# A change to a kernel

A Trainium2 kernel in raw Bass. Each change is traced through the code before it is run; then its result is given, and at the end why.

## The inputs

From the reference program:

~~~python
kernel_name = 'mk_gnn_resnorm_d2_gnn_r8_2a0757'
~~~

The reference program's inputs, by name, type and shape:

~~~text
x: float32 [12500, 128]
src: int32 [200000]
dst: int32 [200000]
edge_attr_128: float32 [200000, 128]
L0_gnn_W_l: float32 [128, 128]
L0_gnn_W_r: float32 [128, 128]
L0_gnn_att: float32 [4, 32]
L0_gnn_bias: float32 [128]
L0_gnn_ln_gamma: float32 [128]
L0_gnn_ln_beta: float32 [128]
L1_gnn_W1: float32 [128, 128]
L1_gnn_b1: float32 [128]
L1_gnn_W2: float32 [128, 128]
L1_gnn_b2: float32 [128]
~~~

## The kernel

This version passes the check below. Parts that the changes do not touch are left out, as marked.

~~~python
from contextlib import ExitStack
import concourse.bass as bass
from concourse import mybir
F32 = mybir.dt.float32
I32 = mybir.dt.int32
ALU = mybir.AluOpType
ACT = mybir.ActivationFunctionType
AX = mybir.AxisListType
P = 128
D = 128
H = 4
C = D // H
T = 8
G = P * T
U = 4
UP = 10
R = 5
HC = C + 1
WC = H * HC + H
NA = 48
# ... lines 21 to 25 left out
EXTRA = 0
LAST = 2
REAL = 12500
# ... lines 29 to 35 stand in the diff
    def __add__(self, n):
        return Group(self.j, self.c + n, self.u)
    def times(self, a, b=0):
        return a * self.c + b if self.j is None else self.j * (self.u * a) + (a * self.c + b)
    def use(self, a, b, ring=U):
        at = a * (self.c // ring) + b
        return at if self.j is None else self.j * (a * (self.u // ring)) + at
    def at_least(self, n):
        return self.j is not None or self.c >= n
def node_loop(eng, pairs, stages):
    def steps(j, numbers):
        for c in numbers:
            for stage, lag in stages:
                if j is not None or 0 <= c - lag < pairs:
                    stage(Group(j, c - lag, UP))
    steps(None, range(UP))
    with eng.Fori(0, pairs // UP - 1) as j:
        steps(j, range(UP, 2 * UP))
    steps(None, range(pairs, pairs + max(lag for _, lag in stages)))
def sweep(eng, groups, step, ends=None, layer=0, back=1):
# ... lines 56 to 67 left out
def walk(eng, tag, groups, step, back, extra=0, wants=()):
# ... lines 69 to 95 left out
def wait_alone(eng, waits, sem, value):
    eng.wait_ge(sem, value)
    eng.sem_inc(waits, 1)
class Chain:
    def __init__(self, eng, sem):
        self.eng, self.sem, self.base, self.n = eng, sem, 0, 0
    def at(self, base, n=0):
        self.base, self.n = base, n
    def mark(self, ins):
        self.n += 1
        ins.then_inc(self.sem, 1)
    def link(self, ins):
        self.mark(ins)
        self.eng.wait_ge(self.sem, self.base + self.n)
def build(nc, a, out, edges, groups, blocks):
    nodes, real = blocks * P, REAL
    pairs = blocks // 2
# ... lines 113 to 120 left out
    with ctx:
# ... lines 122 to 126 left out
        xr_table = nc.dram_tensor("xr_table", (nodes + P, D), F32, kind="Internal").ap()
        sums_table = nc.dram_tensor("sums_table", (nodes + P, WC), F32, kind="Internal").ap()
        e_table = nc.dram_tensor("e_table", (nodes, H), F32, kind="Internal").ap()
# ... lines 130 to 135 left out
        node_id = sb("node_id", [P, blocks])
# ... lines 137 to 139 left out
        att_col = sb("att_col", [P, 1])
        att_heads = sb("att_heads", [P, NA])
# ... lines 142 to 148 left out
        ends_i = sb("ends_i", [1, 2 * groups], I32)
        firsts = sb("firsts", [P, groups])
        first_f = sb("first_f", [1, groups])
        ones = sb("ones", [1, P])
        spans = sb("spans", [1, 2 * groups], I32)
        starts = sb("starts", [1, groups + EXTRA + 2], I32)
        spots = groups // U + LAST
        homes = sb("homes", [1, spots + 2], I32)
        xr = sb("xr", [P, blocks + 1, D])
        sums = sb("sums", [P, blocks, WC])
        e_self = sb("e_self", [P, blocks, H])
        src_idx = [sb(f"src_idx{s}", [P, T], I32) for s in range(U)]
        dst_near = [sb(f"dst_near{s}", [P, T + 2], I32) for s in range(U)]
        dst_row = [sb(f"dst_row{s}", [P, G + T], I32) for s in range(U)]
# ... lines 163 to 167 left out
        prod = sb("prod", [P, T, D])
        wmsg = [sb(f"wmsg{s}", [P, T, WC]) for s in range(2)]
        win = sb("win", [P, WC])
        dst_big, dst_rel = [sb(f"dst_big{s}", [P, T + 2]) for s in range(2)], sb("dst_rel", [P, T])
# ... lines 172 to 178 left out
        r_exp, first_node = sb("r_exp", [P, H]), sb("first_node", [P, U])
# ... lines 180 to 198 left out
        firsts_bank = pA[0][:, 0:groups]
# ... lines 200 to 202 left out
        def S(name):
            if name not in sems:
                sems[name] = nc.alloc_semaphore(name)
            return sems[name]
        def end_phase(*kept):
            ending = [n for n in sems if n not in kept]
            nc.clear_and_free_semaphores([sems[n] for n in ending])
            nc.all_engine_barrier()
            for n in ending:
                del sems[n]
# ... lines 213 to 216 left out
        xr_rows = xr_table[0:nodes, :].rearrange("(q p b) d -> p q (b d)", b=2, p=P)
# ... lines 218 to 227 left out
        ring_c = (slots(node_of[0]) + slots(node_of[1]))[0:R]
        ring_d = (slots(dst_row[0]) + slots(dst_row[1]))[0:R]
        ring_e = (slots(dst_row[2]) + slots(dst_row[3]))[0:R]
        def split(t):
            return t[:, :, :].rearrange("p (q b) k -> p q b k", b=2)
        xr_pair, e_self_pair, sums_pair = split(xr[:, 0:blocks, :]), split(e_self), split(sums)
        xr_of = xr[:, 0:blocks, :].rearrange("p (q b) d -> p q (b d)", b=2)
        def heads_of(t):
            return t.rearrange("p b (h c) -> p b h c", h=H)
        def two(t):
            return t[:, :].unsqueeze(1).to_broadcast([P, 2, D])
        with nc.Block() as block:
            @block.sync
            def _(sp):
                for t, n in ((w_lr[:, 0:D], "W_l"), (w_lr[:, DW:DW + D], "W_r")):
                    sp.dma_start(t, a[n]).then_inc(S("products_in"), 16)
                def load(q):
                    if q.at_least(2 * R):
                        sp.wait_ge(S("x_taken"), q.times(1, 1 - 2 * R))
                    s = q.c % (2 * R)
# ... lines 248 to 262 stand in the diff
                pool.memset(ident[:, :], 0.0).then_inc(S("ident0"), 1)
                pool.wait_ge(S("ident0"), 1)
                pool.affine_select(out=ident[:, :], in_=ident[:, :], compare_op=ALU.not_equal, fill=1.0,
                                   base=0, pattern=[[-1, P]], channel_multiplier=1).then_inc(S("ident_ready"), 1)
# ... lines 267 to 272 stand in the diff
                    pool.tensor_tensor(e_of, e_of, ring_w[q.c % R][:, :, D:DW], ALU.add).then_inc(S("e_made"), 1)
                node_loop(pool, pairs, [(add_linear, 0)])
            @block.tensor
            def _(pe):
                pe.wait_ge(S("ident_ready"), 1)
                def across(q):
                    pe.wait_ge(S(f"x_in{q.c % (2 * R)}"), q.use(16, 16, 2 * R))
                    if q.at_least(2):
                        pe.wait_ge(S("xT_ready"), q.times(1, -1))
                    for b in range(2):
                        ins = pe.transpose((pT1, pT2)[q.c % 2][:, b * P:(b + 1) * P], ring_x[q.c % (2 * R)][:, b, :],
                                           ident[:, :])
                    ins.then_inc(S("x_taken"), 1)
                def product(q):
                    pe.wait_ge(S("xT_ready"), q.times(1, 1))
                    if not q.at_least(1):
                        pe.wait_ge(S("products_in"), 32)
                        pe.wait_ge(S("linear_ready"), 1)
                    if q.at_least(2):
                        pe.wait_ge(S("xr_ready"), q.times(1, -1))
                        pe.wait_ge(S("self_added"), q.times(1, -1))
                    for b in range(2):
# ... lines 295 to 303 stand in the diff
                act.dma_start(att_col[:, :], a["att"].rearrange("(p o) -> p o", o=1)).then_inc(S("att_in"), 16)
                act.preload_act_table_set("natural_log_exp_and_others")
                act.wait_ge(S("eps_made"), 1)
                act.activation(warm[:, :], eps[:, :], ACT.Copy).then_inc(S("act_ready"), 1)
                ends = a["dst"][1:1 + groups * G].rearrange("(o g e) -> o g e", o=1, e=G)
                end_of = ends_i[:, :].rearrange("o (g k) -> o g k", k=2)
# ... lines 310 to 317 stand in the diff
                    n = min(P, nodes - first)
                    act.dma_start(x1_table[first:first + n, :], win[0:n, 0:D]).then_inc(S("pad_out"), 16)
                def copy_xT(q):
                    act.wait_ge(S("x_taken"), q.times(1, 1))
                    pT = (pT1, pT2)[q.c % 2]
                    act.activation(ring_a[q.c % R], pT[:, 0:2 * P].rearrange("p (b n) -> p b n", b=2), ACT.Copy)\
                       .then_inc(S("xT_ready"), 1)
                def copy_out(q):
                    s = q.c % R
                    act.wait_ge(S("lr_ready"), q.times(1, 1))
                    if q.at_least(R):
                        act.wait_ge(S(f"xl_out{s}"), q.use(16, 0, R))
                        act.wait_ge(S("e_made"), q.times(1, 1 - R))
# ... lines 331 to 333 left out
                node_loop(act, pairs, [(copy_xT, 0), (copy_out, 1)])
                act.wait_ge(S("act_ready"), 1)
                act.wait_ge(S("pad_out"), 16 + 16 * -(-(nodes - real) // P))
            @block.vector
            def _(v):
                done = 0
                def link(ins):
                    nonlocal done
                    done += 1
                    ins.then_inc(S("node_chain"), 1)
                    v.wait_ge(S("node_chain"), done)
                v.memset(eps[:, :], EPS).then_inc(S("eps_made"), 1)
                v.memset(win[:, :], 0.0).then_inc(S("zeros_ready"), 1)
                v.wait_ge(S("att_in"), 32)
                v.wait_ge(S("products_in"), 32)
                att_part = relu_h[0][:, 0, :]
                link(v.tensor_tensor(att_part, w_lr[:, 0:D], att[:, :], ALU.mult))
                link(v.tensor_reduce(w_lr[:, D:DW], att_part.rearrange("p (h c) -> p h c", h=H), AX.X, ALU.add))
                link(v.tensor_scalar(w_lr[:, D:DW], w_lr[:, D:DW], GAT_SLOPE, None, ALU.mult))
                v.sem_inc(S("linear_ready"), 1)
                link(v.tensor_scalar(att[:, :], att[:, :], 1.0 - GAT_SLOPE, None, ALU.mult))
# ... lines 355 to 360 left out
                v.memset(carry_b[:, :], -BIG)
                v.wait_ge(S("iota_ready"), 2)
# ... lines 363 to 402 stand in the diff
                    v.wait_ge(S("xr_ready"), n)
                    r = lr_bank[q.c % 2][:, :, DW:DW + D]
                    v.tensor_tensor(h_self, ring_w[q.c % R][:, :, 0:D], r, ALU.add).then_inc(S("self_added"), 1)
                    v.wait_ge(S("self_added"), n)
                    v.scalar_tensor_tensor(h_self, h_self, 0.0, two(att), ALU.max, ALU.mult).then_inc(S("self_weighed"), 1)
                def sum_self(q):
                    v.wait_ge(S("self_weighed"), q.times(1, 1))
# ... lines 410 to 419 stand in the diff
            if "xl" in tables:
                for s in range(R):
                    eng.wait_ge(S(f"xl_out{s}"), 16 * (pairs // R))
# ... lines 423 to 431 left out
        def sums_of(k0, k1):
            return msets[:, k0:k1, at_sums:at_sums + 2 * WC].rearrange("p f (b k) -> p f b k", b=2)
# ... lines 434 to 473 left out
        def load_sums(act, start, k, landed):
            act.dma_start(piece(k, at_sums, 2 * WC), at_rows(sums_table, act, start, WC)).then_inc(S(landed), 16)
# ... lines 476 to 522 left out
        def variances(v, k0, k1, tag, n):
# ... lines 524 to 531 left out
            v.tensor_scalar(st[:, :, :, 8], st[:, :, :, 7], EPS, None, ALU.add).then_inc(S(f"{tag}_var_eps"), 1)
# ... lines 533 to 535 left out
        def refine(v, k0, k1, tag, n):
# ... lines 537 to 539 left out
            v.tensor_tensor(square, guess, guess, ALU.mult).then_inc(S(f"{tag}_square"), 1)
            v.wait_ge(S(f"{tag}_square"), n)
            v.scalar_tensor_tensor(square, square, -0.5, st[:, :, :, 8], ALU.mult, ALU.mult).then_inc(S(f"{tag}_error"), 1)
            v.wait_ge(S(f"{tag}_error"), n)
            v.scalar_tensor_tensor(guess, square, 1.5, guess, ALU.add, ALU.mult).then_inc(S(f"{tag}_root"), 1)
# ... lines 545 to 551 left out
            sp.dma_start(dst_near[s][:, 0:n + 2], bass.AP(a["dst"].tensor, g.times(G), [[n, P], [1, n + 2]]))\
              .then_inc(S(f"near_in0{s}"), 16)
            sp.dma_start(dst_row[s][:, 0:n * P + 2], bass.AP(a["dst"].tensor, g.times(G), [[0, P], [1, n * P + 2]]))\
              .then_inc(S(f"row_in0{s}"), 16)
        def load_sources(sp, g):
            s, n = g.c % U, tiles(g)
            sp.wait_ge(S("src_taken0"), g.times(1, 2))
            sp.dma_start(src_idx[s][:, 0:n], bass.AP(a["src"].tensor, g.times(G), [[n, P], [1, n]]))\
              .then_inc(S(f"src_in0{s}"), 16)
        with nc.Block() as block:
            @block.sync
            def _(sp):
                base, n, n_more, home = (sp.alloc_register(r) for r in ("sp_base", "sp_n", "sp_n_more", "sp_home"))
                sp.reg_mov(n_more, 0)
                def window(first):
                    rows_at = sp.snap(first, min_val=0, max_val=nodes - 1)
                    return bass.AP(xr_table.tensor, rows_at * D, [[D, P], [1, D]])
                def step(g, near):
                    if g.j is None and g.c >= groups:
                        return
                    if merge_phase(g) == 3:
                        m = merge_of(g)
                        sp.load([home], homes[0:1, bass.ds(m.times(1), 1)])
                        wait_alone(sp, sp_waits, S("e_out"), 16)
                        wait_alone(sp, sp_waits, S("m_residual"), m.times(1, 1))
                        load_rows(sp, home, 0, "m_rows_in")
                    s = g.c % U
# ... lines 579 to 584 stand in the diff
                    def further():
                        sp.reg_add(base, base, P)
                        sp.reg_add(n_more, n_more, 1)
# ... lines 588 to 595 stand in the diff
                for k in range(LAST):
                    load_rows(sp, last_homes[k], 1 + k, "last_rows_in")
                for s in range(BACK):
                    sp.wait_ge(S(f"rows_free0{s}"), groups // U + 1)
                    sp.dma_start(src_idx[s][:, :], bass.AP(a["src"].tensor, s * G, [[T, P], [1, T]]))\
                      .then_inc(S(f"src_in1{s}"), 16)
            @block.gpsimd
            def _(pool):
                tables_stored(pool, ("xl",))
                def gather(s, n):
                    for t in range(n):
                        pool.indirect_dma_start(rows[s][:, t, 0:DW], None, xl_table[:, :],
                                                bass.IndirectOffsetOnAxis(ap=src_idx[s][:, t:t + 1], axis=0))\
                            .then_inc(S(f"gathered0{s}"), 16)
                with pool.Fori(0, groups // U - 1) as j:
                    for s in range(U):
                        wait_alone(pool, pool_waits, S(f"src_in0{s}"), j * 16 + 16)
                        wait_alone(pool, pool_waits, S(f"rows_free0{s}"), j + 1)
                        gather(s, T)
                for s in range(U):
                    wait_alone(pool, pool_waits, S(f"src_in0{s}"), 16 * (groups // U))
# ... lines 617 to 619 left out
            def _(pe):
# ... lines 621 to 625 left out
                pe.sem_inc(S("xr_more_used"), 1)
                pe.sem_inc(S("node_more_used"), 1)
                pe.sem_inc(S("edge_more_used"), 1)
                pe.sem_inc(S("m_residual"), 1)
# ... lines 630 to 637 left out
                def targets(g, span):
# ... lines 639 to 643 left out
                    def further():
# ... lines 645 to 650 left out
                        pe.sem_inc(S("node_more_used"), 1)
# ... lines 652 to 669 left out
                def sum_up(g, span):
# ... lines 671 to 677 left out
                    def further():
# ... lines 679 to 682 left out
                        pe.sem_inc(S("summed"), 1)
# ... lines 684 to 704 left out
                def step(g, near):
# ... lines 706 to 728 left out
                    if g.at_least(1):
# ... lines 730 to 732 left out
                    if not g.at_least(1):
                        turn_pens(g + 1).then_inc(S("first_turned"), 1)
                    if g.at_least(1):
# ... lines 736 to 738 left out
                sweep(pe, groups, step, spans)
            @block.scalar
            def _(act):
                n, n_win, n_out, node = (act.alloc_register(r) for r in ("act_n", "act_n_win", "act_n_out", "act_node"))
                act.reg_mov(n_win, 0)
                act.reg_mov(n_out, 0)
# ... lines 745 to 758 stand in the diff
                def next_home(m):
                    act.load([home], homes[0:1, bass.ds(m.times(1, 1), 1)])
                def merge_exp(m, k0, k1):
# ... lines 762 to 766 left out
                def merge_out(m, k, start):
                    act.wait_ge(S("m_b_offset"), m.times(1, 1))
                    act.wait_ge(S("x1_out"), m.times(16, 16))
# ... lines 770 to 778 stand in the diff
                        act.wait_ge(S("h_ready"), g.times(2, half + 1))
                        act.activation(relu_h[0][:, k:to, :], ph[0][:, k:to, :], ACT.Relu, scale=1.0 - GAT_SLOPE)\
                           .then_inc(S("relu_ready"), 1)
# ... lines 782 to 784 left out
                def keep(g, span, between):
                    def visit(k):
# ... lines 787 to 789 left out
                        act.wait_ge(S("win_out"), count(n_out))
                        act.activation(win[:, :], pA[k][:, 0:WC], ACT.Copy).then_inc(S("win_ready"), 1)
                        if k == 0 and not (g.j is None and g.c + 2 >= groups):
# ... lines 793 to 796 left out
                        at = act.snap(node, min_val=0, max_val=nodes - 1)
                        act.dma_start(bass.AP(sums_table.tensor, at * WC, [[WC, P], [1, WC]]), win[:, :])\
                           .then_inc(S("win_out"), 16)
# ... lines 800 to 812 left out
                def enlarge(g):
                    act.wait_ge(S(f"near_in0{g.c % U}"), g.use(16, 16))
                    n = tiles(g) + 2
                    act.activation(dst_big[g.c % 2][:, 0:n], dst_near[g.c % U][:, 0:n], ACT.Copy, scale=BIG).then_inc(S("big_made"), 1)
# ... lines 817 to 829 left out
                def step(g, near):
# ... lines 831 to 843 left out
                    if not (g.j is None and g.c + 1 >= groups):
# ... lines 845 to 847 left out
                    def exp_now():
                        if not (g.j is None and g.c >= groups):
# ... lines 850 to 856 left out
                    if g.at_least(1):
                        keep(g + -1, near(g + -1), exp_now)
                    else:
# ... lines 860 to 865 stand in the diff
                    if merge_phase(g) == 4:
                        merge_out(merge_of(g), 0, home)
                        next_home(merge_of(g))
                sweep(act, groups, step, spans)
                last_homes = act_last[:] = [act.alloc_register(f"act_home{k}") for k in range(LAST)]
                act.load(last_homes, homes[0:1, spots - LAST:spots])
                act.reg_add(n_out, n_out, 16)
                wait_alone(act, act_waits, S("win_out"), count(n_out))
# ... lines 874 to 876 left out
            def _(v):
# ... lines 878 to 882 left out
                for s in range(U):
                    v.sem_inc(S(f"rows_free0{s}"), 1)
                v.sem_inc(S("dst_taken0"), U)
                v.sem_inc(S("src_taken0"), U)
# ... lines 887 to 896 stand in the diff
                    first, to = first_node[:, s:s + 1], tiles(g) * P
                    ids = dst_row[s][:, 1:1 + to].rearrange("n (p t) -> n p t", t=tiles(g))
                    def further():
# ... lines 900 to 902 left out
                        v.tensor_scalar(first, first, float(P), None, ALU.add).then_inc(S("more_chain"), 1)
                        v.wait_ge(S("more_chain"), count(n_hide))
                        v.tensor_scalar(in_tiles(node_more, tiles(g)), ids, first, None, ALU.is_equal).then_inc(S("node_more_made"), 1)
# ... lines 906 to 908 left out
                    v.tensor_tensor(last_node[:, s:s + 1], first, dst_row[s][:, to:to + 1], ALU.is_equal)
                def pens_of(g):
                    return step_pen if tiles(g) == T else last_step_pen
                def prepare(g):
                    big, n = dst_big[g.c % 2], tiles(g)
                    v.wait_ge(S("big_made"), g.times(1, 1))
                    v.tensor_tensor(by_head(pens_of(g), n)[:, :, 1:n], big[:, 1:n].unsqueeze(1).to_broadcast([P, H, n - 1]),
                                    big[:, 2:n + 1].unsqueeze(1).to_broadcast([P, H, n - 1]), ALU.subtract)\
# ... lines 917 to 921 left out
                def maxima(g):
# ... lines 923 to 926 left out
                    v.tensor_tensor(by_head(logit, n), by_head(products, n), linear, ALU.add).then_inc(S("logits_made"), 1)
# ... lines 928 to 930 left out
                    v.tensor_tensor_scan(run[:, 0:H * n][:, ::-1], pens[:, :0:-1], fwd[:, 0:H * n][:, ::-1], -BIG,
                                         ALU.add, ALU.max).then_inc(S("run_ready"), 1)
                def weigh(g):
# ... lines 934 to 936 left out
                    v.tensor_tensor(heads[:, :, :, 0:C], rows[s][:, 0:n, 0:D].rearrange("p t (h c) -> p t h c", h=H),
                                    weights[:, :, 0:n].rearrange("p h t -> p t h").unsqueeze(3).to_broadcast([P, n, H, C]), ALU.mult)\
                     .then_inc(S(f"rows_free0{s}"), 1)
                def carry(g):
                    if g.at_least(1):
# ... lines 942 to 944 left out
                        v.tensor_tensor(by(carried), by(pick), r_exp[0:1, :].unsqueeze(2).to_broadcast([1, H, HC]),
                                        ALU.mult).then_inc(S("carried_made"), 1)
                        v.wait_ge(S("carried_made"), g.times(1, 1))
                        v.tensor_tensor(first_message, first_message, carried[:, 0:H * HC], ALU.add)
                def across(g):
# ... lines 950 to 952 left out
                    v.tensor_tensor_scan(carry_f[:, 1:P + 1], row_pen[:, 0, :], pT1[0:H, 0:P], carry_f[:, 0:1],
                                         ALU.add, ALU.max)
                    v.tensor_tensor_scan(carry_b[:, P - 1::-1], row_pen[:, 1, ::-1], pT1[0:H, 2 * P - 1:P - 1:-1],
# ... lines 956 to 962 stand in the diff
                                                        near_row.unsqueeze(1).to_broadcast([P, n_of, P]), ALU.is_equal)
                    def further():
# ... lines 965 to 968 left out
                        v.tensor_scalar(dst_rel[:, 0:n_of], dst_rel[:, 0:n_of], -float(P), None, ALU.add)\
# ... lines 970 to 973 left out
                def shift(g):
# ... lines 975 to 978 left out
                    v.tensor_tensor(from_fn, back[:, 0:H].unsqueeze(2).to_broadcast([P, H, n]),
                                    pen_first[g.c % 2][:, 0:n].unsqueeze(1).to_broadcast([P, H, n]), ALU.add)
                    soft.link(v.tensor_tensor(from_bn, back[:, H:2 * H].unsqueeze(2).to_broadcast([P, H, n]),
                                              pen_last[g.c % 2][:, 0:n].unsqueeze(1).to_broadcast([P, H, n]), ALU.add))
# ... lines 983 to 1015 left out
                def clear_neighbours(m):
                    n = (blocks + 1) * P - m.c * clear if m.j is None else clear
                    v.tensor_copy(neigh_t[:, bass.ds(m.times(clear), min(n, clear))], zero[:, :].to_broadcast([P, min(n, clear)]))
                def step(g, near):
                    last = g + -1
                    more = not (g.j is None and g.c >= groups)
# ... lines 1022 to 1028 stand in the diff
                    if not (g.j is None and g.c + 1 >= groups):
                        further_one_hots(g + 1, near(g + 1))
                    if g.at_least(1):
# ... lines 1032 to 1034 left out
                    if not (g.j is None and g.c + 2 >= groups):
                        first_of(g + 2)
                    if g.at_least(1):
                        edge_one_hot(last, near(last))
                    if not (g.j is None and g.c + 1 >= groups):
# ... lines 1040 to 1075 left out
        with nc.Block() as block:
# ... lines 1077 to 1085 left out
            def _(act):
# ... lines 1087 to 1092 left out
                for f in range(LAST):
                    wait_alone(act, act_waits, S("last_made"), 1 + f)
                    wait_alone(act, act_waits, S("x1_out"), 16 * (spots - LAST + 1 + f))
                    act.dma_start(at_rows(x1_table, act, act_last[f], D), piece(1 + f, at_out)).then_inc(S("x1_out"), 16)
                wait_alone(act, act_waits, S("x1_out"), 16 * spots + 16)
                n64 = act.alloc_register("act_n64")
                act.reg_mov(n64, 64)
                def rest_scales(start, n, n16):
# ... lines 1101 to 1104 left out
                    act.sem_inc(S("rest_ready"), 1)
# ... lines 1106 to 1118 left out
            def _(v):
# ... lines 1120 to 1154 left out
                def rest_steps(start, n, n16):
                    links = [0]
                    def link(ins):
                        links[0] += 1
                        ins.then_inc(S(f"rest_link{links[0]}"), 1)
                        wait_alone(v, v_waits, S(f"rest_link{links[0]}"), n())
                    wait_alone(v, v_waits, S("rest_ready"), n())
                    link(weights_in(v, 0, 1, link))
                    v.sem_inc(S("rest_exp_in"), 1)
# ... lines 1164 to 1196 left out
        with nc.Block() as block:
            @block.sync
            def _(sp):
                sp.dma_start(dst_all[:, 0:groups - 1, :], bass.AP(a["dst"].tensor, 1, [[T, P], [G, groups - 1], [1, T]]))\
                  .then_inc(S("dsts_in"), 16)
                sp.dma_start(dst_all[:, groups - 1, 0:tiles_of_last],
                             bass.AP(a["dst"].tensor, 1 + (groups - 1) * G, [[tiles_of_last, P], [1, tiles_of_last]]))\
# ... lines 1204 to 1207 left out
                def load(g):
                    s, n = g.c % U, tiles(g)
                    sp.wait_ge(S("neigh_summed"), g.times(1, 1))
                    if g.at_least(BACK):
                        sp.dma_start(src_idx[s][:, 0:n], bass.AP(a["src"].tensor, g.times(G), [[n, P], [1, n]]))\
                          .then_inc(S(f"src_in1{s}"), 16)
                    for p, parts, w in [(0, P, T)] if n == T else shares_of_last:
                        src = bass.AP(a["edge_attr"].tensor, g.times(G * D, p * n * D), [[n * D, parts], [1, w * D]])
                        sp.dma_start(attr[s][p:p + parts, 0:w, :].rearrange("p t d -> p (t d)"), src).then_inc(S(f"attr_in{s}"), 16)
# ... lines 1217 to 1244 left out
            def _(pe):
                n, n_sum = pe.alloc_register("pe1_n"), pe.alloc_register("pe1_n_sum")
                pe.reg_mov(n_sum, 0)
                pe.sem_inc(S("neigh_summed"), U)
# ... lines 1249 to 1254 left out
                pe.sem_inc(S("x1_used"), U)
                pe.sem_inc(S("z_made"), 2)
# ... lines 1257 to 1301 left out
            def _(act):
                act.sem_inc(S("normed"), 1)
                act.sem_inc(S("rows_out"), 32)
# ... lines 1305 to 1335 left out
                act.sem_inc(S("left_done"), 1)
                def finish_left(start, n, n16):
# ... lines 1338 to 1347 left out
                    act.sem_inc(S("left_done"), 1)
                left_over(act, "act1l", finish_left, left, P)
            @block.vector
            def _(v):
# ... lines 1352 to 1354 left out
                v.sem_inc(S("added"), U)
                v.sem_inc(S("hT_made"), 1)
                v.sem_inc(S("act_made"), 1)
# ... lines 1358 to 1361 left out
                v.tensor_tensor(rel_all[:, groups - 1, 0:tiles_of_last], dst_all[:, groups - 1, 0:tiles_of_last],
                                firsts[:, groups - 1:groups].to_broadcast([P, tiles_of_last]), ALU.subtract).then_inc(S("rel_made"), 1)
# ... lines 1364 to 1374 left out
                def mark_further(g, span):
                    def further():
                        v.reg_add(n_sum, n_sum, 1)
                        v.reg_add(at, at, P)
                        v.tensor_scalar(rel_more[:, 0:tiles(g)], rel_more[:, 0:tiles(g)], -float(P), None, ALU.add).then_inc(S("rel_more"), 1)
# ... lines 1380 to 1382 left out
                        v.tensor_tensor(nodes_from(at), nodes_from(at), more_bank, ALU.add).then_inc(S("more_added"), 1)
# ... lines 1384 to 1388 left out
                def add(g, span):
# ... lines 1390 to 1393 left out
                def hidden(of, start, ready):
                    v.scalar_tensor_tensor(of, across_bank, 2.0, nodes_from(start), ALU.mult, ALU.add).then_inc(S(ready), 1)
                def leaky_of(of, ready):
                    v.scalar_tensor_tensor(of, of, MLP_SLOPE, z_bank, ALU.mult, ALU.max).then_inc(S(ready), 1)
# ... lines 1398 to 1448 left out
def kernel(**inputs):
# ... lines 1450 to 1453 left out
    src, dst = np.asarray(inputs["src"]), np.asarray(inputs["dst"])
    n, edges = x.shape[0], src.shape[0]
    blocks = -(-(n + 1) // (2 * UP * P)) * 2 * UP
    groups = -(-edges // (U * G)) * U
# ... lines 1458 to 1477 left out
~~~

## The check

Each version is built for the chip and then run in the instruction-level simulator with its race detector on. The run must end, and the outputs must be finite and agree with the reference within bounds. A version can fail by a data race, a semaphore race, a deadlock, NaN or inf, wrong values, a read of memory that it has not written, or a refusal by the build. The simulator fills memory that was never written with NaN and refuses most reads of bytes that still belong to an earlier tile.

## Change 1, to the kernel above

~~~diff
--- before.py
+++ after.py
@@ -29,7 +29,7 @@
 SPAN = 2 * P
 LAG = 1
 BACK = 3
-AHEAD = 1
+AHEAD = 2
 class Group:
     def __init__(self, j, c, u=U):
         self.j, self.c, self.u = j, c, u
@@ -248,15 +248,15 @@
                     sp.dma_start(ring_x[s], x_pair[q.times(1)]).then_inc(S(f"x_in{s}"), 16)
                 def store(q):
                     s = q.c % R
+                    if q.j is None and q.c < AHEAD:
+                        sp.dma_start(src_idx[q.c][:, :], bass.AP(a["src"].tensor, q.c * G, [[T, P], [1, T]]))\
+                          .then_inc(S(f"src_in0{q.c}"), 16)
                     sp.wait_ge(S("xl_ready"), q.times(1, 1))
                     sp.dma_start(xl_pair[q.times(1)], ring_w[s]).then_inc(S(f"xl_out{s}"), 16)
-                    if s == R - 1:
+                    if s == R - 1 and q.c % UP < R:
                         sp.wait_ge(S("xr_ready"), q.times(1, 1))
                         sp.dma_start(xr_rows[:, bass.ds(q.times(1, 1 - R), R), :], xr_of[:, bass.ds(q.times(1, 1 - R), R), :])\
                           .then_inc(S("xr_out"), 16)
-                for g in range(AHEAD):
-                    sp.dma_start(src_idx[g][:, :], bass.AP(a["src"].tensor, g * G, [[T, P], [1, T]]))\
-                      .then_inc(S(f"src_in0{g}"), 16)
                 node_loop(sp, pairs, [(load, 0), (store, 7)])
             @block.gpsimd
             def _(pool):
@@ -267,6 +267,26 @@
                 pool.iota(iota_i[:, :], pattern=[[1, P]], base=0, channel_multiplier=0).then_inc(S("iota_ready"), 1)
                 pool.iota(ids_i[:, :], pattern=[[P, blocks]], base=0, channel_multiplier=1)\
                     .then_inc(S("iota_ready"), 1)
+                link = Chain(pool, S("const_chain")).link
+                pool.wait_ge(S("ends_in"), 32)
+                ends_f, behind = (prod[:, :, :].rearrange("p t d -> p (t d)")[0:1, k:k + n] for k, n in ((0, 2 * groups), (512, groups - 1)))
+                firsts_f, lasts_f = (ends_f.rearrange("o (g k) -> o g k", k=2)[:, :, k] for k in range(2))
+                pool.memset(ones[:, :], 1.0)
+                link(pool.tensor_copy(ends_f[:, 0:2 * groups - 1], ends_i[:, 0:2 * groups - 1]))
+                pool.memset(ends_f[:, 0:1], 0.0)
+                pool.memset(ends_f[:, 2 * groups - 1:2 * groups], float(real - 1))
+                link(pool.tensor_scalar(behind, lasts_f[:, 0:groups - 1], 1.0, None, ALU.add))
+                link(pool.tensor_tensor(firsts_f[:, 1:groups], firsts_f[:, 1:groups], behind, ALU.subtract))
+                link(pool.tensor_scalar(firsts_f[:, 1:groups], firsts_f[:, 1:groups], 0.0, None, ALU.min))
+                link(pool.tensor_tensor(firsts_f[:, 1:groups], firsts_f[:, 1:groups], behind, ALU.add))
+                pool.tensor_copy(first_f[:, :], firsts_f).then_inc(S("first_ready"), 1)
+                link(pool.tensor_tensor(lasts_f, lasts_f, firsts_f, ALU.subtract))
+                pool.tensor_copy(spans[:, :], ends_f)
+                pool.wait_ge(S("att_in"), 32)
+                link(pool.memset(att_heads[:, :], 0.0))
+                for h in range(H):
+                    link(pool.tensor_copy(att_heads[C * h:C * (h + 1), h:h + 1], att_col[C * h:C * (h + 1), :]))
+                pool.sem_inc(S("consts_made"), 1)
                 def add_linear(q):
                     pool.wait_ge(S("self_summed"), q.times(1, 1))
                     e_of = e_self_pair[:, q.times(1)]
@@ -295,9 +315,10 @@
                         ins = pe.matmul(lr_bank[q.c % 2][:, b, 0:DW + D], ring_a[q.c % R][:, b, :], w_lr[:, :],
                                         start=True, stop=True)
                     ins.then_inc(S("lr_ready"), 1)
+                    if q.j is None and q.c == 8:
+                        pe.wait_ge(S("first_ready"), 1)
+                        pe.matmul(firsts_bank, ones[:, :], first_f[:, :], start=True, stop=True).then_inc(S("first_spread"), 1)
                 node_loop(pe, pairs, [(across, 0), (product, 1)])
-                pe.wait_ge(S("first_ready"), 1)
-                pe.matmul(firsts_bank, ones[:, :], first_f[:, :], start=True, stop=True).then_inc(S("first_spread"), 1)
             @block.scalar
             def _(act):
                 act.dma_start(att[:, :], a["att"].partition_broadcast(P)).then_inc(S("att_in"), 16)
@@ -310,8 +331,6 @@
                 with nc.allow_non_contiguous_dma(reason="one number of each group"):
                     act.dma_start(end_of[:, :, 0:1], ends[:, :, 0:1]).then_inc(S("ends_in"), 16)
                     act.dma_start(end_of[:, 0:groups - 1, 1:2], ends[:, 0:groups - 1, G - 1:G]).then_inc(S("ends_in"), 16)
-                    act.dma_start(end_of[:, groups - 1:groups, 1:2],
-                                  a["dst"][edges:edges + 1].rearrange("(o g e) -> o g e", o=1, e=1)).then_inc(S("ends_in"), 16)
                 act.wait_ge(S("zeros_ready"), 1)
                 act.dma_start(xr_table[nodes:nodes + P, :], win[:, 0:D]).then_inc(S("pad_out"), 16)
                 for first in range(real, nodes, P):
@@ -363,40 +382,6 @@
                 v.tensor_copy(node_row[:, :], iota_i[:, :])
                 link(v.tensor_copy(node_id[:, :], ids_i[:, :]))
                 link(v.tensor_scalar(first_row[:, :], node_row[0:1, :], 0.0, None, ALU.is_equal))
-                v.wait_ge(S("ends_in"), 48)
-                pair_of = [t[:, :].rearrange("o (g k) -> o g k", k=2) for t in (ends_i, spans)]
-                link(v.tensor_copy(spans[:, :], ends_i[:, :]))
-                v.memset(ones[:, :], 1.0)
-                v.tensor_copy(first_f[:, :], pair_of[0][:, :, 0]).then_inc(S("first_ready"), 1)
-                link(v.tensor_tensor(pair_of[1][:, :, 1], pair_of[0][:, :, 1], pair_of[0][:, :, 0], ALU.subtract))
-                link(v.tensor_scalar(pair_of[1][:, :, 1], pair_of[1][:, :, 1], 7, None, ALU.arith_shift_right))
-                passed, limits, step_on = (prod[:, :, :].rearrange("p t d -> p (t d)")[0:1, k:k + groups + EXTRA] for k in (0, 256, 512))
-                v.memset(limits, -float(real))
-                v.memset(step_on, -float(P))
-                link(v.memset(starts[:, 0:1], 0))
-                link(v.tensor_scalar(limits[:, 0:groups - 1], first_f[:, 1:groups], -1.0, None, ALU.mult))
-                link(v.tensor_tensor_scan(passed, step_on, limits, 0.0, ALU.add, ALU.max))
-                v.tensor_scalar(starts[:, 1:groups + EXTRA], passed[:, 0:groups + EXTRA - 1], -float(nodes - P), -1.0,
-                                ALU.max, ALU.mult)
-                rest = starts[:, groups + EXTRA + 1:groups + EXTRA + 2]
-                link(v.tensor_scalar(rest, passed[:, groups + EXTRA - 1:groups + EXTRA], float(real + P - 1), None, ALU.add))
-                link(v.tensor_scalar(rest, rest, 7, None, ALU.arith_shift_right))
-                link(v.tensor_scalar(starts[:, groups + EXTRA:groups + EXTRA + 1], passed[:, groups + EXTRA - 1:groups + EXTRA],
-                                     -1.0, None, ALU.mult))
-                passed, limits, step_on = (prod[:, :, :].rearrange("p t d -> p (t d)")[0:1, k:k + spots] for k in (768, 832, 896))
-                v.memset(limits, -float(real))
-                v.memset(step_on, -float(SPAN))
-                link(v.memset(homes[:, 0:1], 0))
-                link(v.tensor_scalar(limits[:, 0:groups // U], first_f[:, 0:groups:U], -1.0, None, ALU.mult))
-                link(v.tensor_tensor_scan(passed, step_on, limits, 0.0, ALU.add, ALU.max))
-                v.tensor_scalar(homes[:, 1:spots], passed[:, 0:spots - 1], -float(nodes - SPAN), -1.0, ALU.max, ALU.mult)
-                rest = homes[:, spots + 1:spots + 2]
-                link(v.tensor_scalar(rest, passed[:, spots - 1:spots], float(real + SPAN - 1), None, ALU.add))
-                link(v.tensor_scalar(rest, rest, 8, None, ALU.arith_shift_right))
-                link(v.tensor_scalar(homes[:, spots:spots + 1], passed[:, spots - 1:spots], -1.0, None, ALU.mult))
-                link(v.memset(att_heads[:, :], 0.0))
-                for h in range(H):
-                    link(v.tensor_copy(att_heads[C * h:C * (h + 1), h:h + 1], att_col[C * h:C * (h + 1), :]))
                 def hidden_self(q):
                     n = q.times(1, 1)
                     h_self = ring_d[q.c % R]
@@ -410,10 +395,12 @@
                     v.tensor_reduce(e_self_pair[:, q.times(1)], heads_of(ring_d[q.c % R]), AX.X, ALU.add)\
                      .then_inc(S("self_summed"), 1)
                 node_loop(v, pairs, [(hidden_self, 0), (sum_self, 1)])
-                v.wait_ge(S("e_made"), pairs)
+                v.wait_ge(S("consts_made"), 1)
+                span_counts = spans[:, :].rearrange("o (g k) -> o g k", k=2)[:, :, 1]
+                v.tensor_scalar(span_counts, span_counts, 7, None, ALU.arith_shift_right)
                 v.wait_ge(S("first_spread"), 1)
                 v.tensor_copy(firsts[:, :], firsts_bank)
-        end_phase("xr_out", *[f"xl_out{s}" for s in range(R)], *[f"src_in0{g}" for g in range(AHEAD)])
+                v.wait_ge(S("e_made"), pairs)
         def tables_stored(eng, tables):
             if "xr" in tables:
                 eng.wait_ge(S("xr_out"), 16 * (pairs // R))
@@ -579,6 +566,8 @@
                     load_group(sp, g)
                     span = near(g)
                     if not g.at_least(1):
+                        for q in range(R, pairs, UP):
+                            sp.dma_start(xr_rows[:, q:q + R, :], xr_of[:, q:q + R, :]).then_inc(S("xr_out"), 16)
                         tables_stored(sp, ("xr", "xl"))
                     sp.dma_start(xr_win[s][:, :], window(span[0])).then_inc(S(f"xr_in{s}"), 16)
                     sp.reg_mov(base, span[0])
@@ -588,8 +577,12 @@
                         wait_alone(sp, sp_waits, S("xr_more_used"), sp.snap(n_more, min_val=1, max_val=1 << 20))
                         sp.dma_start(xr_more[:, :], window(base)).then_inc(S("xr_more_in"), 16)
                     further_windows(sp, n, span, further)
-                    if not (g.j is None and g.c + AHEAD >= groups):
-                        load_sources(sp, g + AHEAD)
+                    if g.at_least(AHEAD - 1) and not (g.j is None and g.c + 1 >= groups):
+                        load_sources(sp, g + 1)
+                    if not g.at_least(1):
+                        sp.wait_ge(S("homes_made"), 1)
+                        sp.dma_start(e_table.rearrange("(q p b) h -> p q (b h)", p=P, b=2),
+                                     e_self[:, :, :].rearrange("p (q b) h -> p q (b h)", b=2)).then_inc(S("e_out"), 16)
                 sweep(sp, groups, step, spans)
                 last_homes = [sp.alloc_register(f"sp_home{k}") for k in range(LAST)]
                 sp.load(last_homes, homes[0:1, spots - LAST:spots])
@@ -745,14 +738,11 @@
                 count = lambda r: act.snap(r, min_val=1, max_val=1 << 20)
                 home = act.alloc_register("act_home")
                 act.sem_inc(S("x1_out"), 16)
-                act.load([home], homes[0:1, 0:1])
                 for t, of in ((bias, "bias"), (gamma, "gamma"), (beta, "beta"), (b2, "b2")):
                     act.dma_start(t[:, :], a[of].partition_broadcast(P)).then_inc(S("late_in"), 16)
                 for t, of in ((w1, "W1"), (w2, "W2")):
                     act.dma_start(t[:, :], a[of]).then_inc(S("late_in"), 16)
                 act.dma_start(b1[:, :], a["b1"].rearrange("(p o) -> p o", o=1)).then_inc(S("late_in"), 16)
-                act.dma_start(e_table.rearrange("(q p b) h -> p q (b h)", p=P, b=2),
-                              e_self[:, :, :].rearrange("p (q b) h -> p q (b h)", b=2)).then_inc(S("e_out"), 16)
                 def merge_load(m):
                     wait_alone(act, act_waits, S("win_out"), count(n_out) + 16)
                     load_sums(act, home, 0, "m_sums_in")
@@ -770,9 +760,13 @@
                     scaled(act, k, piece(k, at_out), out_of_bank[k]).then_inc(S("m_b_normed"), 1)
                     wait_alone(act, act_waits, S("m_b_normed"), m.times(1, 1))
                     act.dma_start(at_rows(x1_table, act, start, D), piece(k, at_out)).then_inc(S("x1_out"), 16)
-                zeros = bass.AP(sums_table.tensor, 0, [[WC, P], [P * WC, blocks + 1], [1, WC]])
-                act.dma_start(zeros, win[:, :].unsqueeze(1).to_broadcast([P, blocks + 1, WC]))\
-                   .then_inc(S("win_out"), 16)
+                pads = [(0, SPAN // P, P)] + [(real, (nodes + P - real) // P, P)]
+                pads.append((nodes + P - (nodes + P - real) % P, 1, (nodes + P - real) % P))
+                for first, deep, parts in pads:
+                    act.dma_start(bass.AP(sums_table.tensor, first * WC, [[deep * WC, parts], [WC, deep], [1, WC]]),
+                                  win[0:parts, :].unsqueeze(1).to_broadcast([parts, deep, WC])).then_inc(S("sums_padded"), 16)
+                act.wait_ge(S("sums_padded"), 16 * len(pads))
+                act.sem_inc(S("win_out"), 16)
                 def relu(g):
                     for half, k in enumerate(range(0, tiles(g), 4)):
                         to = min(k + 4, tiles(g))
@@ -860,6 +854,8 @@
                         exp_now()
                         act.wait_ge(S("first_turned"), 2)
                         take_pens()
+                        act.wait_ge(S("homes_made"), 1)
+                        act.load([home], homes[0:1, 0:1])
                     if later:
                         node_one_hot(g + 2)
                         enlarge(g + 2)
@@ -887,10 +883,38 @@
                 soft = Chain(v, S("soft_chain"))
                 v.tensor_copy(near_row, node_row[:, :]).then_inc(S("near_row_made"), 1)
                 v.wait_ge(S("near_row_made"), 1)
+                link = Chain(v, S("head_chain")).link
+                def homes_of_merges():
+                    passed, limits, step_on = (prod[:, :, :].rearrange("p t d -> p (t d)")[0:1, k:k + spots] for k in (768, 832, 896))
+                    v.memset(limits, -float(real))
+                    link(v.memset(step_on, -float(SPAN)))
+                    link(v.tensor_scalar(limits[:, 0:groups // U], first_f[:, 0:groups:U], -1.0, None, ALU.mult))
+                    link(v.tensor_tensor_scan(passed, step_on, limits, 0.0, ALU.add, ALU.max))
+                    link(v.tensor_scalar(limits, passed, float(SPAN), 0.0, ALU.add, ALU.min))
+                    v.tensor_scalar(homes[:, 0:spots], limits, -1.0, None, ALU.mult)
+                    rest = homes[:, spots + 1:spots + 2]
+                    link(v.tensor_scalar(rest, passed[:, spots - 1:spots], float(real + SPAN - 1), None, ALU.add))
+                    link(v.tensor_scalar(rest, rest, 8, None, ALU.arith_shift_right))
+                    link(v.tensor_scalar(homes[:, spots:spots + 1], passed[:, spots - 1:spots], -1.0, None, ALU.mult))
+                    v.sem_inc(S("homes_made"), 1)
+                def starts_of_steps():
+                    passed, limits, step_on = (prod[:, :, :].rearrange("p t d -> p (t d)")[0:1, k:k + groups + EXTRA] for k in (0, 256, 512))
+                    v.memset(limits, -float(real))
+                    v.memset(step_on, -float(P))
+                    link(v.memset(starts[:, 0:1], 0))
+                    link(v.tensor_scalar(limits[:, 0:groups - 1], first_f[:, 1:groups], -1.0, None, ALU.mult))
+                    link(v.tensor_tensor_scan(passed, step_on, limits, 0.0, ALU.add, ALU.max))
+                    v.tensor_scalar(starts[:, 1:groups + EXTRA], passed[:, 0:groups + EXTRA - 1], -float(nodes - P), -1.0,
+                                    ALU.max, ALU.mult)
+                    rest = starts[:, groups + EXTRA + 1:groups + EXTRA + 2]
+                    link(v.tensor_scalar(rest, passed[:, groups + EXTRA - 1:groups + EXTRA], float(real + P - 1), None, ALU.add))
+                    link(v.tensor_scalar(rest, rest, 7, None, ALU.arith_shift_right))
+                    link(v.tensor_scalar(starts[:, groups + EXTRA:groups + EXTRA + 1], passed[:, groups + EXTRA - 1:groups + EXTRA],
+                                         -1.0, None, ALU.mult))
                 def first_of(g):
                     s = g.c % U
                     v.wait_ge(S(f"row_in0{s}"), g.use(16, 16))
-                    v.tensor_tensor(first_node[:, s:s + 1], node_id[:, 0:1], dst_row[s][:, 1:2], ALU.add)\
+                    v.tensor_tensor(first_node[:, s:s + 1], node_id[:, 0:1], firsts[:, bass.ds(g.times(1), 1)], ALU.add)\
                      .then_inc(S("first_made"), 1)
                 def further_one_hots(g, span):
                     s = g.c % U
@@ -956,7 +980,7 @@
                                          -BIG, ALU.add, ALU.max).then_inc(S("carry_ready"), 1)
                 def edge_one_hot(g, span):
                     s, n_of = g.c % U, tiles(g)
-                    v.tensor_tensor(dst_rel[:, 0:n_of], dst_near[s][:, 1:n_of + 1], dst_row[s][:, 1:2].to_broadcast([P, n_of]),
+                    v.tensor_tensor(dst_rel[:, 0:n_of], dst_near[s][:, 1:n_of + 1], firsts[:, bass.ds(g.times(1), 1)].to_broadcast([P, n_of]),
                                     ALU.subtract).then_inc(S("dst_taken0"), 1)
                     wait_alone(v, v_waits, S("dst_taken0"), g.times(1, U + 1))
                     one_hot = lambda k: v.tensor_tensor(edge_of[k][:, 0:n_of, :], dst_rel[:, 0:n_of].unsqueeze(2).to_broadcast([P, n_of, P]),
@@ -1022,7 +1046,9 @@
                     if not g.at_least(1):
                         prepare(g)
                         first_of(g)
+                        homes_of_merges()
                         first_of(g + 1)
+                        starts_of_steps()
                         further_one_hots(g, near(g))
                     if more:
                         maxima(g)
~~~

### Trace

1. The hunks in order.
 - `AHEAD` goes from 1 to 2.
 - SP `store` loads `src_idx[0..1]` (`src_in0{0,1}`) and stores only half of the `xr` batches (`xr_out`).
 - Pool gains the constants: `prod` scratch, `ones`, `first_f`, `spans`, `att_heads`; `const_chain`, `first_ready`, `consts_made`.
 - PE moves the `firsts_bank` matmul to pair 8.
 - Act drops the third `ends_in` DMA.
 - Vector loses that head code, shifts `spans`, and copies `firsts`.
 - `end_phase` between the first two blocks goes.
 - SP in the second block stores the other `xr` batches, changes the source loads, and stores `e_table`.
 - Act zeroes only pads of `sums_table` (`sums_padded`) and loads `home` later.
 - Vector builds `homes` and `starts` in group step 0 (`head_chain`, `homes_made`) and reads `firsts` columns in place of `dst_row`.

2. Source loads. `store` has lag 7, so the static head c=7,8,9 gives q=0,1,2 with `q.j is None`. q=0 and q=1 load groups 0 and 1. The loop has j set, and the tail starts at c=pairs-7. In the second block `g.at_least(AHEAD - 1)` skips g=0, and g=1 loads group 2. Each slot keeps one load per round, so Pool's `j * 16 + 16` holds.

3. `xr` batches. For 12500 nodes, blocks=100 and pairs=50. The condition `s == R - 1 and q.c % UP < R` holds at c=4. The loop's c runs 3..12 with pair 10j+c, for j=0..3: pairs 4,14,24,34. Tail pairs 43..49 include 44. Stored: 0-4, 10-14, ..., 40-44. The second block stores `range(5, 50, 10)`, which is 5-9, ..., 45-49. Ten increments of 16 make 160 = `16 * (pairs // R)`. `tables_stored` follows on SP before the first window is read. Closed for count and rows.

4. Could `xr` be overwritten before the late store reads it? `neigh_t` has (blocks+1)*P columns, like `xr`, and its declaration is left out. If they alias, `clear_neighbours` must follow the stores. The first window is loaded only after all of `xr_out`, and logits depend on that window. A clear after the first logits is therefore ordered. The call site is not printed; no fault shows.

5. Pool constants. `pool.wait_ge(S("ends_in"), 32)` matches the two remaining DMAs. `ends_i`'s last element is no longer loaded, and the copy takes `0:2 * groups - 1`, so nothing unwritten is read. Element 0 and the last are set by memsets after the linked copy. The step for `behind` reads lasts up to groups-2, so the last memset does not matter there. The result is `first[g] = min(first, last[g-1]+1)` and count source `last-first`. The fp32 values are below 2^24. No operand is in PSUM, as the Trainium skill demands for GpSimd.

6. Pool visibility. The GPSIMD page of the Trainium skill warns that consecutive Pool instructions do not order different cores. The arithmetic chain sits in partition 0, one core, and every dependent read has a linked wait. `ones` is partition 0 too, and `first_ready` comes after several later linked operations of that core. The `spans` copy has no increment, but the following linked memset of all of `att_heads` includes core 0, and `consts_made` comes after that wait. Closed.

7. `firsts_bank`. Product q=8 occurs at static c=9, once. Does PE hang on `first_ready`? Pool reaches it after `ends_in`, issued by Act ahead of its loop, and no Pool wait before it needs PE. `firsts_bank` is `pA[0]`; whether `lr_bank` overlaps it is left out. Pairs 9.. would overwrite it if so; no printed line says so. Vector copies it only after `first_spread`.

8. The removed `end_phase`. Two questions: stale counts and the missing barrier. First-block names printed that the removed `end_phase` cleared (`x_taken`, `lr_ready`, `self_added`, `xr_ready`, `first_spread`, `node_chain`, ...) do not recur among second-block names printed (`first_made`, `xr_in`, `big_made`, `head_chain`, ...). The total of semaphores cannot be formed. For the barrier: `end_phase` in the passing code issues clears right after `Block`, before its own `all_engine_barrier`. Those clears would be unordered with waits in other streams unless the end of a `Block` already joins the engines. The end of the block is therefore taken to join them.

9. Does that join cover the unmarked `span_counts` shift and the `firsts` copy? Formerly the shift was linked; now it is followed by waits on `first_spread` and `e_made` only. SP and Act load `spans` into registers early in the second block. The join must drain Vector; the builder's code is not printed. This is the weakest order found, but no line shows it missing.

10. `homes_made` deadlock? SP waits for it at the end of step 0, after `load_group(0)`, the stores and the window. Vector reaches `homes_of_merges` after `prepare(0)` (`big_made` 1, from Act's `enlarge(0)`, from `near_in00`) and `first_of(0)` (`row_in00`). Both DMAs precede SP's wait. `first_of(1)`, which needs SP's step 1, comes after `homes_made`. Act waits later still, after `first_turned`, and `enlarge(1)` needs SP step 1, which is by then free. No cycle.

11. `homes` values. `passed` = -end, end_k = min(end_{k-1}+256, first[4k]). The new home is max(end_k - 256, 0). Old home_k was end_{k-1}, with rows up to end_k final. The new window [end_k-256, end_k) covers them, since end_k - end_{k-1} ≤ 256. With `first_f[0]`=0, home 0 is 0 and covers nothing final; rows are recomputed by merge 1, home 0 again whenever end_1 ≤ 256. All rows above 255 in a window are below first[4k], so already written. The reads of `homes` by Act and SP follow `homes_made`, which follows a linked later Vector operation.

12. Is every row of `sums_table` written before it is read? Pads: (0, 2, 128) covers 0..255; 12928-12500=428, 428//128=3 covers 12500..12883; the last covers 44 rows, 12884..12927. Between, groups write windows from `firsts`, which by step 5 leave no gap, since the next group begins at most at last+1. `sums_padded` is waited for 48 before `win_out` gets its 16 and before `win` is rewritten. Closed.

13. `first_of` and `edge_one_hot` use `firsts[:, bass.ds(g.times(1), 1)]`, a [P,1] fp32 column spread over all partitions by the `ones` matmul. SP's window base comes from `spans`, whose even entries are the same adjusted firsts, so window and one-hot agree. Indices stop at g+2 < groups by the guards. `dst_row` loses readers, never gaining a later one.

14. `prod` reuse in step 0: `homes` uses 768.., `starts` 0/256/512, disjoint for groups ≤ 256; each dependent step is linked. `e_table` is stored by SP before any merge, and SP waits `e_out` 16 at phase 3. `e_self` is complete by `v.wait_ge(S("e_made"), pairs)` and the join.

15. No certain fault appears. The riskiest new access is the register load of `spans` after the unlinked shift, closed only by the join at the end of `Block`, as inferred from the clears in `end_phase`. Next are `pA[0]` written mid-loop and the semaphore total. The semantic pieces (gap filling, pads, homes) fit together, so the forecast is a pass.

Verdict before the run: it passes the check (chance of passing: 73 in 100).

### Result

The version passed the check. It also gave the right result on a Trainium2 chip.

## Why change 1 passed

A near version read memory that it had not written, or went out of bounds:

~~~text
RuntimeError: Attempt to read data for sbuf tensor ends_i (id: 31) accessed memory that's partially uninitialized
~~~

From that version to this one:

~~~diff
--- before.py
+++ after.py
@@ -273,5 +273,5 @@
                 firsts_f, lasts_f = (ends_f.rearrange("o (g k) -> o g k", k=2)[:, :, k] for k in range(2))
                 pool.memset(ones[:, :], 1.0)
-                link(pool.tensor_copy(ends_f, ends_i[:, :]))
+                link(pool.tensor_copy(ends_f[:, 0:2 * groups - 1], ends_i[:, 0:2 * groups - 1]))
                 pool.memset(ends_f[:, 0:1], 0.0)
                 pool.memset(ends_f[:, 2 * groups - 1:2 * groups], float(real - 1))
~~~

The place that the near version broke is the last element of `ends_i`. The change drops the third `ends_in` DMA, the one that filled that element. The two DMAs that remain write `end_of[:, :, 0:1]`, the even elements, and `end_of[:, 0:groups - 1, 1:2]`, the odd elements except the last. Element `2 * groups - 1` is then never written, although `pool.wait_ge(S("ends_in"), 32)` is met exactly.

`link(pool.tensor_copy(ends_f[:, 0:2 * groups - 1], ends_i[:, 0:2 * groups - 1]))` stops one element short, so it reads only written bytes. After it, `pool.memset(ends_f[:, 2 * groups - 1:2 * groups], float(real - 1))` supplies the last end, and `lasts_f` first reads that element in the later subtraction.

The near version copied `ends_i[:, :]` whole. Its message names `ends_i` as "partially uninitialized", which is that one element. The later memset would have replaced the copied value, but the read itself is refused. The deciding rule comes from the check and the message: a copy's read of unwritten memory fails, even where its value is overwritten. In the kernel before the change the third DMA and `v.wait_ge(S("ends_in"), 48)` protected the full read.

The trace in hindsight. The forecast was right. Step 5 decided the case: two DMAs, a wait of 32, a copy of `0:2 * groups - 1`, and memsets for both end elements. The recounted figures hold: 10 `xr` stores give 160, pads cover 0..255, 12500..12883 and 12884..12927, and `sums_padded` is waited for 48.

Steps 8 and 9 rested on a guess that the end of `Block` joins the engines. Steps 4 and 7 left aliasing to unprinted declarations, and step 10 leaned on parts of Act's step that are left out. The passing run shows none of these as a fault in the simulator, and the chip run gave the right result. Step 15 ranked the `spans` load riskiest, while the near version broke at `ends_i`.

To carry over. When a change removes one of several DMAs that fill a buffer, list the elements the remaining DMAs write and compare them with the slice of every remaining read, including a copy whose stray element is overwritten afterwards. A lowered wait count, such as 48 to 32, does not show that the reads were narrowed too.
